# A change to a kernel

A Trainium2 kernel in Tile for eight cores. Each change is traced through the code before it is run; then its result is given, and at the end why.

## The inputs

From the reference program:

~~~python
kernel_name = 'mk_decoder_postln_d1_seqx_r4_13d3c4'
~~~

The reference program's inputs, by name, type and shape, before any split over the cores:

~~~text
x: bfloat16 [4, 1024, 256]
ctx_1024: bfloat16 [4, 154, 256]
L0_attn_A_log: bfloat16 [64]
L0_attn_B: bfloat16 [64, 256]
L0_attn_C: bfloat16 [256, 64]
L0_attn_D: bfloat16 [256]
L0_attn_delta: bfloat16 [256]
L0_attn_gamma: bfloat16 [256]
L0_attn_beta: bfloat16 [256]
L0_attn_freq_align: bfloat16 [256]
L0_attn_reward: bfloat16 [256]
L0_xattn_Wq: bfloat16 [256, 256]
L0_xattn_Wkv: bfloat16 [256, 512]
L0_xattn_Wout: bfloat16 [256, 256]
L0_xattn_bout: bfloat16 [256]
L0_ffn_w1_w: bfloat16 [1024, 256]
L0_ffn_w1_s: bfloat16 [1024]
L0_ffn_w2_w: bfloat16 [1024, 256]
L0_ffn_w2_s: bfloat16 [1024]
L0_ffn_h1_w: bfloat16 [1024, 1024]
L0_ffn_h1_s: bfloat16 [1024]
L0_ffn_h2_w: bfloat16 [1024, 1024]
L0_ffn_h2_s: bfloat16 [1024]
L0_ffn_w3_w: bfloat16 [256, 1024]
L0_ffn_w3_s: bfloat16 [256]
~~~

## The kernel

This version passes the check below. Parts that the changes do not touch are left out, as marked.

~~~python
import numpy as np
import ml_dtypes
import concourse.tile as tile
from concourse import bass, mybir
from concourse.kernels.custom_comms.mesh import (
    tile_mesh_allgather_device,
    tile_mesh_alltoall_device,
)
ACT = mybir.ActivationFunctionType
ALU = mybir.AluOpType
F32 = mybir.dt.float32
BF = mybir.dt.bfloat16
ALL = ("core_a", "core_b", "hbm")
GROUPS = [list(range(8))]
P = 128
EPS = 1e-5
SAFE = 240.0
def input_shard_spec():
    return {
        "ctx_1024": (("core_a", "core_b"), None, None),
        "L0_attn_C": (ALL, None),
        "L0_attn_D": (ALL,),
# ... lines 23 to 30 left out
def kernel(tc, ins, outs):
# ... lines 32 to 42 left out
    mask_d = nc.inline_tensor(mask_np.astype(bf16), "mask_c")
    qtk_np = np.stack([256 * np.arange(4)[None, :] + 2 * k + r for r in range(2)], 1).astype(np.float32)
    qtk_d = nc.inline_tensor(qtk_np, "qtk_c")
    hm_d = nc.inline_tensor((k // 16 == np.arange(6)[None, :]).astype(np.float32), "hm_c")
    hmk_np = np.stack(
        [(6 * g + k // 16 == np.arange(16)[None, :]) & (k < (96, 96, 64)[g]) for g in range(3)], 1
    ).astype(np.float32)
    hmk_d = nc.inline_tensor(hmk_np.astype(bf16), "hmk_c")
    from contextlib import ExitStack
    with ExitStack() as st:
        cp = st.enter_context(tc.sbuf_pool(name="const", bufs=1))
        wp = st.enter_context(tc.sbuf_pool(name="work", bufs=4))
        ps = st.enter_context(tc.psum_pool(name="ps", bufs=2))
        ssm = ExitStack()
        sp_ = ssm.enter_context(tc.sbuf_pool(name="ssm", bufs=1))
        alog = cp.tile([64, 1], BF, name="alog")
        nc.sync.dma_start(out=alog[:], in_=ins["L0_attn_A_log"][:].unsqueeze(1))
        dl0 = cp.tile([64, 1], BF, name="dl0")
        nc.scalar.dma_start(out=dl0[:], in_=ins["L0_attn_delta"][0:1].partition_broadcast(64))
        u = sp_.tile([P, 4, 8, 32], BF, name="u")
        va = cp.tile([P, 9, 16, 17], BF, name="va")
        vr = cp.tile([P, 4, 4, 17], BF, name="vr")
        cxT = cp.tile([P, 2, 160], BF, name="cxT")
        lb = [cp.tile([P, 2, 2, 256], BF, name=f"lb{i}") for i in range(2)]
        xv = x[:, :, bass.ds(pid * 32, 32)].rearrange("b (c p) d -> p (b c) d", p=P)
        uv = u[:].rearrange("p b c d -> p (b c) d")
        nc.sync.dma_start(out=uv[:, 0:16], in_=xv[:, 0:16])
        nc.gpsimd.dma_start(out=uv[:, 16:32], in_=xv[:, 16:32])
        ctn = cp.tile([32, 65], BF, name="ctn")
        nc.scalar.dma_start(out=ctn[:, 0:64], in_=ins["L0_attn_C"][:, :])
        nc.sync.dma_start(out=ctn[:, 64:65], in_=ins["L0_attn_D"][:].unsqueeze(1))
        fq = cp.tile([32, 1], BF, name="fq")
        nc.scalar.dma_start(out=fq[:], in_=ins["L0_attn_freq_align"][:].unsqueeze(1))
        rw = cp.tile([1, 32], BF, name="rw")
        nc.sync.dma_start(out=rw[:], in_=ins["L0_attn_reward"][:].unsqueeze(0))
        wtmp = cp.tile([1, 1], F32, name="wtmp")
        nc.vector.memset(wtmp[:], 0.0)
        nc.scalar.activation(out=wtmp[:], in_=wtmp[:], func=ACT.Exp)
        expo = sp_.tile([64, 256], F32, name="expo")
        nc.gpsimd.iota(expo[:, 0:128], [[-1, 128]], base=127, channel_multiplier=0, allow_small_or_imprecise_dtypes=True)
        nc.gpsimd.iota(expo[:, 128:256], [[1, 128]], base=1, channel_multiplier=0, allow_small_or_imprecise_dtypes=True)
        ident = cp.tile([P, P], BF, name="ident")
        nc.gpsimd.memset(ident[:], 1.0)
        nc.gpsimd.affine_select(
            out=ident[:], in_=ident[:], pattern=[[-1, P]], compare_op=ALU.is_equal, fill=0.0, base=0, channel_multiplier=1
        )
        rt = sp_.tile([65, 256], BF, name="rt")
        nc.vector.memset(rt[:], 0.0)
        nc.vector.memset(rt[64:65, 127:128], 1.0)
        e0 = sp_.tile([1, P], BF, name="e0")
        nc.vector.memset(e0[:], 0.0)
        nc.vector.memset(e0[:, 0:1], 1.0)
        rrow = sp_.tile([1, 2, 4, 8, 16], BF, name="rrow")
        nc.vector.memset(rrow[:], 0.0)
        hc = sp_.tile([64, 4, 8, 32], BF, name="hc")
        nc.vector.memset(hc[:], 0.0)
        RG = [96, 96, 64]
        wkp = cp.tile([P, 2, 3, P], BF, name="wkp")
        wqp = cp.tile([P, 2, 3, P], BF, name="wqp")
        kbias = cp.tile([P, 3], F32, name="kbias")
        nc.vector.memset(wkp[:], 0.0)
        nc.vector.memset(wqp[:], 0.0)
        nc.vector.memset(kbias[:], 0.0)
        nc.vector.memset(kbias[96:97, :], 1.0)
        nc.vector.memset(cxT[:], 0.0)
        nc.vector.memset(va[:, :, :, 16:17], 1.0)
        nc.vector.memset(vr[:], 0.0)
        for z_ in lb:
            nc.vector.memset(z_[:, :, :, 0:64], 0.0)
        gam = cp.tile([P, 256], BF, name="gam")
        nc.scalar.dma_start(out=gam[:], in_=ins["L0_attn_gamma"][:].partition_broadcast(P))
        bet = cp.tile([P, 256], BF, name="bet")
        nc.sync.dma_start(out=bet[:], in_=ins["L0_attn_beta"][:].partition_broadcast(P))
        xb = cp.tile([P, 8, 256], BF, name="xb")
        nc.sync.dma_start(
            out=xb[:],
            in_=x[bass.ds(bidx, 1), :, :].rearrange("o (c p) d -> p (o c) d", p=P),
        )
        w1n = cp.tile([P, 256], BF, name="w1n")
        nc.sync.dma_start(out=w1n[:], in_=ins["L0_ffn_w1_w"][:, :])
        w2n = cp.tile([P, 256], BF, name="w2n")
        nc.sync.dma_start(out=w2n[:], in_=ins["L0_ffn_w2_w"][:, :])
        h1n = cp.tile([P, 8, P], BF, name="h1n")
        nc.sync.dma_start(out=h1n[:], in_=ins["L0_ffn_h1_w"].rearrange("(o p) i -> p o i", p=P))
        h2n = cp.tile([P, 8, P], BF, name="h2n")
        nc.sync.dma_start(out=h2n[:], in_=ins["L0_ffn_h2_w"].rearrange("(o p) i -> p o i", p=P))
        w3n = cp.tile([P, 2, P], BF, name="w3n")
        nc.sync.dma_start(out=w3n[:], in_=ins["L0_ffn_w3_w"].rearrange("(o p) i -> p o i", p=P))
        s3 = cp.tile([P, 256], BF, name="s3")
        nc.sync.dma_start(out=s3[:], in_=ins["L0_ffn_w3_s"][:].partition_broadcast(P))
        wkv = cp.tile([P, 2, 512], BF, name="wkv")
        nc.sync.dma_start(out=wkv[:], in_=ins["L0_xattn_Wkv"].rearrange("(k p) o -> p k o", p=P))
        wq = cp.tile([P, 2, 256], BF, name="wq")
        nc.sync.dma_start(out=wq[:], in_=ins["L0_xattn_Wq"].rearrange("(k p) o -> p k o", p=P))
        cx = cp.tile([P, 2, 256], BF, name="cx")
        nc.sync.dma_start(out=cx[:, 0, :], in_=ctx[0, 0:128, :])
        nc.sync.dma_start(out=cx[0:26, 1, :], in_=ctx[0, 128:154, :])
        qtk = cp.tile([P, 4], F32, name="qtk")
        nc.gpsimd.dma_start(out=qtk[:], in_=qtk_d[:, bass.ds(par, 1), :].rearrange("k o t -> k (o t)"))
        hmk = cp.tile([P, 3, 16], BF, name="hmk")
        nc.gpsimd.dma_start(out=hmk[:], in_=hmk_d[:])
        hm = cp.tile([P, 6], F32, name="hm")
        nc.gpsimd.dma_start(out=hm[:], in_=hm_d[:])
        mask = cp.tile([P, 64], BF, name="mask")
        nc.sync.dma_start(out=mask[:], in_=mask_d[:, bass.ds(par, 1), :].rearrange("k o t -> k (o t)"))
        wo = cp.tile([P, 2, 256], BF, name="wo")
        nc.sync.dma_start(out=wo[:], in_=ins["L0_xattn_Wout"].rearrange("(k p) o -> p k o", p=P))
        bo = cp.tile([1, 256], BF, name="bo")
        nc.sync.dma_start(out=bo[:], in_=ins["L0_xattn_bout"][:].unsqueeze(0))
        sc = {}
        for nm in ("w1_s", "w2_s", "h1_s", "h2_s"):
            s = cp.tile([P, 8], BF, name="s" + nm)
            nc.sync.dma_start(out=s[:], in_=ins["L0_ffn_" + nm].rearrange("(o p) -> p o", p=P))
            sc[nm] = s
        la = cp.tile([64, 1], F32, name="la")
        nc.scalar.activation(out=la[:], in_=alog[:], func=ACT.Exp)
        nc.vector.scalar_tensor_tensor(out=la[:], in0=la[:], scalar=-1.0, in1=dl0[:], op0=ALU.mult, op1=ALU.mult)
        nc.scalar.activation(out=rt[0:64, 0:128], in_=expo[:, 0:128], func=ACT.Exp, scale=la[:, 0:1])
        wt = sp_.tile([64, P], BF, name="wt")
        a128 = cp.tile([64, 1], F32, name="a128")
        nc.scalar.activation(out=a128[:], in_=la[:], func=ACT.Exp, scale=128.0)
        nc.scalar.activation(out=wt[:], in_=expo[:, 128:256], func=ACT.Exp, scale=la[:, 0:1])
        nc.vector.tensor_scalar(out=ctn[:], in0=ctn[:], scalar1=fq[:, 0:1], scalar2=None, op0=ALU.mult)
        cps = ps.tile([65, 32], BF, name="cps", tag="mm")
        nc.tensor.transpose(cps[:], ctn[:], ident[0:32, 0:32])
        ctf = cp.tile([65, 32], BF, name="ctf")
        nc.vector.tensor_copy(out=ctf[:], in_=cps[:])
        vps = ps.tile([P, 64], BF, name="vps", tag="mm")
        nc.tensor.transpose(vps[:], rt[0:64, 0:128], ident[0:64, 0:64])
        vw = sp_.tile([P, 64], BF, name="vw")
        nc.vector.tensor_copy(out=vw[:], in_=vps[:])
        sps = ps.tile([64, 2, 512], F32, name="sps", tag="S")
        for h in range(2):
            nc.tensor.matmul(
                sps[:, h, :], vw[:], u[:, 2 * h : 2 * h + 2, :, :].rearrange("p b c d -> p (b c d)"),
                start=True, stop=True,
            )
        for b in range(4):
            nc.gpsimd.tensor_copy(out=rrow[:, :, b, 0, :], in_=rw[:].rearrange("o (h d) -> o h d", h=2))
        tt = sp_.tile([P, 32, P], BF, name="tt")
        for g in range(8):
            tp = ps.tile([P, 16, 32], F32, name="tp", tag=("mm", "pv")[g % 2])
            for i in range(16):
                p = g * 16 + i
                nc.tensor.matmul(tp[:, i, :], rt[:, 127 - p : 255 - p], ctf[:], start=True, stop=True)
            dst = tt[:, :, g * 16 : g * 16 + 16].rearrange("q d p -> q p d")
            if g in (2, 4, 6):
                nc.vector.tensor_copy(out=dst, in_=tp[:])
            else:
                nc.scalar.copy(out=dst, in_=tp[:])
        hst = sp_.tile([64, 8, 4, 32], F32, name="hst")
        sv = sps[:].rearrange("n h (b c d) -> n (h b) c d", b=2, c=8)
        for c in range(1, 8):
            if c == 1:
                nc.vector.tensor_copy(out=hst[:, c], in_=sv[:, :, 0, :])
            else:
                nc.vector.scalar_tensor_tensor(
                    out=hst[:, c], in0=hst[:, c - 1], scalar=a128[:, 0:1],
                    in1=sv[:, :, c - 1, :], op0=ALU.mult, op1=ALU.add,
                )
            hci = nc.gpsimd.tensor_tensor(
                out=hc[:, :, c, :], in0=hst[:, c], in1=ctf[0:64].unsqueeze(1).to_broadcast([64, 4, 32]), op=ALU.mult
            )
        snd = sp_.tile([P, 8, 8, 32], BF, name="snd")
        sw = snd[:].rearrange("p (b r) c d -> p r b c d", r=2)
        for dh in range(2):
            yps = ps.tile([P, 32, 16], F32, name="yps", tag="S")
            nc.tensor.matmul(
                yps[:].rearrange("p c d -> p (c d)"), e0[:],
                rrow[:, dh].rearrange("o b c d -> o (b c d)"), start=True, stop=True,
            )
            for d in range(16):
                nc.tensor.matmul(
                    yps[:, :, d], tt[:, dh * 16 + d, :],
                    u[:, :, :, dh * 16 + d].rearrange("p b c -> p (b c)"),
                    start=False, stop=True, skip_group_check=True,
                )
            nc.tensor.matmul(
                yps[:], wt[:],
                hc[:, :, :, dh * 16 : dh * 16 + 16].rearrange("n b c d -> n (b c) d"),
                start=False, stop=True, skip_group_check=True,
            )
            yv = yps[:].rearrange("p (b c) d -> p b c d", c=8)
            nc.vector.tensor_copy(out=sw[:, 0, :, :, dh * 16 : dh * 16 + 16], in_=yv)
            nc.scalar.copy(out=sw[:, 1, :, :, dh * 16 : dh * 16 + 16], in_=yv)
        with tc.issue_after(hci.ins):
            for wp_, w_ in ((wkp, wkv), (wqp, wq)):
                for g in range(3):
                    nc.gpsimd.tensor_copy(out=wp_[:, :, g, 0 : RG[g]], in_=w_[:, :, 96 * g : 96 * g + RG[g]])
            for i in range(4):
                xc = xb[:, 2 * i : 2 * i + 2, :]
                nc.gpsimd.tensor_tensor(out=xc, in0=xc, in1=bet[:].unsqueeze(1).to_broadcast([P, 2, 256]), op=ALU.add)
        rcv = cp.tile([P, 8, 8, 32], BF, name="rcv")
        tile_mesh_alltoall_device(
            tc, rcv[:].rearrange("p r c d -> p r (c d)"), snd[:].rearrange("p r c d -> p r (c d)"),
            replica_groups=GROUPS,
        )
        ssm.close()
        fp = st.enter_context(tc.sbuf_pool(name="ffn", bufs=2))
        wTa = cp.tile([P, 512], BF, name="wTa")
        wTb = cp.tile([P, 1024], BF, name="wTb")
        wTc = cp.tile([P, 1280], BF, name="wTc")
        tp = ps.tile([P, 4, P], BF, name="wtp", tag="mm")
        for i in range(4):
            nc.tensor.transpose(tp[:, i, :], (w1n, w2n)[i // 2][:, (i % 2) * P : (i % 2) * P + P], ident[:])
        nc.vector.tensor_copy(out=wTa[:], in_=tp[:].rearrange("p a b -> p (a b)"))
        for src, dst in ((h1n, wTb), (h2n, wTc)):
            tp = ps.tile([P, 8, P], BF, name="wtp", tag="mm")
            for i in range(8):
                nc.tensor.transpose(tp[:, i, :], src[:, i, :], ident[:])
            nc.vector.tensor_copy(out=dst[:, 0:1024], in_=tp[:].rearrange("p a b -> p (a b)"))
        tp = ps.tile([P, 2, P], BF, name="wtp", tag="mm")
        for i in range(2):
            nc.tensor.transpose(tp[:, i, :], w3n[:, i, :], ident[:])
        nc.vector.tensor_tensor(out=wTc[:, 1024:1280], in0=tp[:].rearrange("p a b -> p (a b)"), in1=s3[:], op=ALU.mult)
        wAa = cp.tile([P, 8, 512], BF, name="wAa")
        wAb = cp.tile([P, 8, 1024], BF, name="wAb")
        wAc = cp.tile([P, 8, 1280], BF, name="wAc")
        for src, dst in ((wTa, wAa), (wTb, wAb), (wTc, wAc)):
            tile_mesh_allgather_device(tc, dst[:], src[:], "R p f -> S p R f", replica_groups=GROUPS)
        def w_lhsT(nm, kb, o):
            if nm == "w1_w":
                return wAa[:, o, kb * P : kb * P + P]
            if nm == "w2_w":
                return wAa[:, o, 256 + kb * P : 256 + kb * P + P]
            return (wAb if nm == "h1_w" else wAc)[:, kb, o * P : o * P + P]
        s1h = cp.tile([P, 8], F32, name="s1h")
        nc.gpsimd.tensor_scalar(out=s1h[:], in0=sc["w1_s"][:], scalar1=0.5, scalar2=None, op0=ALU.mult)
        s12 = cp.tile([P, 8], F32, name="s12")
        nc.gpsimd.tensor_tensor(out=s12[:], in0=s1h[:], in1=sc["w2_s"][:], op=ALU.mult)
        for nm in ("h1_s", "h2_s"):
            sf = cp.tile([P, 8], F32, name="f" + nm)
            nc.gpsimd.tensor_copy(out=sf[:], in_=sc[nm][:])
            sc[nm] = sf
        nhalf = cp.tile([P, 8], F32, name="nhalf")
        nc.gpsimd.memset(nhalf[:], -0.5)
        ones1 = cp.tile([1, P], BF, name="ones1")
        nc.gpsimd.memset(ones1[:], 1.0)
        zrow = cp.tile([1, 512], BF, name="zrow")
        nc.gpsimd.memset(zrow[:], 0.0)
        def ln_stats(src_list, n, name):
            mv = wp.tile([P, n, 2], F32, name="mv" + name, tag="mv")
            for i, s in enumerate(src_list):
                stt = wp.tile([P, 6], F32, name="st", tag="st")
                nc.vector.bn_stats(out=stt[:], in_=s)
                nc.vector.bn_aggr(out=mv[:, i, :], in_=stt[:])
            rs = wp.tile([P, n], F32, name="rs" + name, tag="rs")
            nc.vector.tensor_scalar(out=rs[:], in0=mv[:, :, 1], scalar1=EPS, scalar2=None, op0=ALU.add)
            nc.gpsimd.tensor_tensor(out=rs[:], in0=rs[:], in1=nhalf[:, 0:n], op=ALU.pow)
            return mv, rs
        def neg_mr(mv, rs, n):
            nm_ = wp.tile([P, n], F32, name="nmr", tag="nmr")
            nc.vector.scalar_tensor_tensor(
                out=nm_[:], in0=mv[:, :, 0], scalar=-1.0, in1=rs[:], op0=ALU.mult, op1=ALU.mult
            )
            return nm_
        kT = cp.tile([P, 3, 1184], BF, name="kT")
        qT = cp.tile([P, 3, 512], BF, name="qT")
        qm = cp.tile([P, 16, 512], BF, name="qm")
        kx = cp.tile([P, 3, 2], F32, name="kx")
        qx = cp.tile([P, 3, 2], F32, name="qx")
        tp = ps.tile([P, 2, 160], BF, name="ctp", tag="mm")
        for kb in range(2):
            nc.tensor.transpose(tp[:, kb, 0:128], cx[:, 0, kb * P : kb * P + P], ident[:])
            nc.tensor.transpose(tp[:, kb, 128:154], cx[0:26, 1, kb * P : kb * P + P], ident[0:26, 0:26])
        nc.scalar.copy(out=cxT[:, :, 0:154], in_=tp[:, :, 0:154])
        for g in range(3):
            pc = ps.tile([P, 160], F32, name="pc", tag="mm")
# ... lines 311 to 313 left out
        pv0 = ps.tile([P, 256], F32, name="pv0", tag="mm")
        for kb in range(2):
            nc.tensor.matmul(pv0[:], cxT[:, kb, 0:128], wkv[:, kb, 256:512], start=kb == 0, stop=kb == 1)
        nc.scalar.copy(out=va[:, 8, :, 0:16], in_=pv0[:].rearrange("p (h d) -> p h d", h=16))
        prv = ps.tile([32, 256], F32, name="prv", tag="mm")
        for kb in range(2):
            nc.tensor.matmul(prv[:], cxT[:, kb, 128:160], wkv[:, kb, 256:512], start=kb == 0, stop=kb == 1)
        rstage = cp.tile([32, 16, 17], BF, name="rstage")
        nc.gpsimd.memset(rstage[:], 0.0)
        nc.gpsimd.memset(rstage[0:26, :, 16:17], 1.0)
        nc.scalar.copy(out=rstage[:, :, 0:16], in_=prv[:].rearrange("p (h d) -> p h d", h=16))
# ... lines 325 to 329 left out
        x1T = cp.tile([P, 2, 1024], BF, name="x1T")
        xoT = cp.tile([P, 2, 512], BF, name="xoT")
        z = cp.tile([P, 8, 256], BF, name="z")
        def scale_rows(dst, src, mv, rs, i):
            nc.vector.tensor_scalar(
                out=dst, in0=src, scalar1=mv[:, i, 0:1], scalar2=rs[:, i : i + 1], op0=ALU.subtract, op1=ALU.mult
            )
        def ln_first(hh):
            return ln_stats([rcv[:, :, 4 * hh + i, :] for i in range(4)], 4, "a")
        def ln_second(hh, st_):
            mv, rs = st_
            tt_ = (nc.vector, nc.gpsimd)[hh].tensor_tensor
            if hh:
                nmr = neg_mr(mv, rs, 4)
            for p2 in range(2):
                zz = z[:, 4 * hh + 2 * p2 : 4 * hh + 2 * p2 + 2, :]
                for i in range(2):
                    c, k_ = 4 * hh + 2 * p2 + i, 2 * p2 + i
                    zc = z[:, c, :].rearrange("p (r d) -> p r d", r=8)
                    if hh:
                        nc.scalar.activation(
                            out=zc, in_=rcv[:, :, c, :], func=ACT.Identity,
                            scale=rs[:, k_ : k_ + 1], bias=nmr[:, k_ : k_ + 1],
                        )
                    else:
                        scale_rows(zc, rcv[:, :, c, :], mv, rs, k_)
                tt_(out=zz, in0=zz, in1=gam[:].unsqueeze(1).to_broadcast([P, 2, 256]), op=ALU.mult)
                tt_(out=zz, in0=zz, in1=xb[:, 4 * hh + 2 * p2 : 4 * hh + 2 * p2 + 2, :], op=ALU.add)
            return ln_stats([z[:, 4 * hh + i, :] for i in range(4)], 4, "b")
        def x1_rows(hh, st_):
            mv, rs = st_
            for p2 in range(2):
                s = 2 * hh + p2
                for i in range(2):
                    scale_rows(z[:, 2 * s + i, :], z[:, 2 * s + i, :], mv, rs, 2 * p2 + i)
                tp = ps.tile([P, 2, 256], BF, name="xtp", tag="mm")
                for i in range(2):
                    for kb in range(2):
                        nc.tensor.transpose(
                            tp[:, kb, i * P : (i + 1) * P], z[:, 2 * s + i, kb * P : (kb + 1) * P], ident[:]
                        )
                nc.scalar.copy(out=x1T[:, :, 256 * s : 256 * s + 256], in_=tp[:])
                if hh == 0:
                    nc.vector.tensor_copy(
                        out=xoT[:, :, 128 * s : 128 * s + 128], in_=tp[:, :, bass.ds(par, 128, step=2)]
                    )
                else:
                    nc.gpsimd.tensor_copy(
                        out=xoT[:, :, 128 * s : 128 * s + 128], in_=x1T[:, :, bass.ds(par + 256 * s, 128, step=2)]
                    )
        def project(hh):
            k0, q0 = 512 * hh, 256 * hh
            for g in range(3):
                pk = ps.tile([P, 512], F32, name="pk", tag=("S", "mm")[hh])
                for kb in range(2):
                    nc.tensor.matmul(pk[:], wkp[:, kb, g, :], x1T[:, kb, k0 : k0 + 512], start=kb == 0, stop=kb == 1)
                nc.scalar.activation(
                    out=kT[:, g, 160 + k0 : 672 + k0], in_=pk[:], func=ACT.Identity, bias=kbias[:, g : g + 1]
                )
                pq = ps.tile([P, 256], F32, name="pq", tag=("pv", "mm")[hh])
                for kb in range(2):
                    nc.tensor.matmul(pq[:], wqp[:, kb, g, :], xoT[:, kb, q0 : q0 + 256], start=kb == 0, stop=kb == 1)
                nc.scalar.copy(out=qT[:, g, q0 : q0 + 256], in_=pq[:])
                nh = (6, 6, 4)[g]
                na = (2, 2, 1)[g] if hh == 0 else 0
                for i in range(nh - na, nh):
                    nc.scalar.activation(
                        out=qm[:, 6 * g + i, q0 : q0 + 256], in_=pq[:], func=ACT.Copy, scale=hm[:, i : i + 1]
                    )
                for i in range(nh - na):
                    nc.vector.tensor_scalar(
                        out=qm[:, 6 * g + i, q0 : q0 + 256], in0=qT[:, g, q0 : q0 + 256],
                        scalar1=hm[:, i : i + 1], scalar2=None, op0=ALU.mult,
                    )
        def maxima(hh, g):
            q0 = 256 * hh
            nc.vector.tensor_reduce(
                out=kx[:, g, hh : hh + 1], in_=kT[:, g, 672 * hh : 672 * hh + 672 - 160 * hh],
                axis=mybir.AxisListType.X, op=ALU.max, apply_absolute_value=True,
            )
            nc.vector.tensor_reduce(
                out=qx[:, g, hh : hh + 1], in_=qT[:, g, q0 : q0 + 256], axis=mybir.AxisListType.X,
                op=ALU.max, apply_absolute_value=True,
            )
        def bound():
            kxm = cp.tile([P, 3], F32, name="kxm")
            nc.vector.tensor_reduce(out=kxm[:], in_=kx[:], axis=mybir.AxisListType.X, op=ALU.max)
            nc.vector.tensor_scalar(out=kxm[:], in0=kxm[:], scalar1=1e15, scalar2=None, op0=ALU.min)
            qxm = cp.tile([P, 3], F32, name="qxm")
            nc.vector.tensor_reduce(out=qxm[:], in_=qx[:], axis=mybir.AxisListType.X, op=ALU.max)
            prod = cp.tile([P, 3], BF, name="prod")
            nc.vector.scalar_tensor_tensor(
                out=prod[:], in0=qxm[:], scalar=1e15, in1=kxm[:], op0=ALU.min, op1=ALU.mult
            )
            bp = ps.tile([1, 16], F32, name="bp", tag="mm")
            for g in range(3):
                nc.tensor.matmul(bp[:], prod[:, g : g + 1], hmk[:, g, :], start=g == 0, stop=g == 2)
            bmx = cp.tile([1, 1], F32, name="bmx")
            nc.vector.tensor_reduce(out=bmx[:], in_=bp[:], axis=mybir.AxisListType.X, op=ALU.max)
            flag = cp.tile([1, 1], mybir.dt.int32, name="flag")
            nc.vector.tensor_scalar(out=flag[:], in0=bmx[:], scalar1=SAFE, scalar2=None, op0=ALU.is_gt)
            return flag
        def values(hh):
            for c in range(4 * hh, 4 * hh + 4):
                pvv = ps.tile([P, 256], F32, name="pvv", tag="mm")
                for kb in range(2):
                    nc.tensor.matmul(
                        pvv[:], x1T[:, kb, c * P : c * P + P], wkv[:, kb, 256:512], start=kb == 0, stop=kb == 1
                    )
                nc.scalar.copy(out=va[:, c, :, 0:16], in_=pvv[:].rearrange("p (h d) -> p h d", h=16))
        NPB = 3
        zb = []
        for i in range(NPB):
            zb.append(cp.tile([P, 2, 512], BF, name=f"pb{i}"))
        x2 = cp.tile([P, 4, 256], BF, name="x2")
        x2T = cp.tile([P, 2, 512], BF, name="x2T")
        fin = cp.tile([P, 4, 256], BF, name="fin")
        prem = cp.tile([P, 4, 512], BF, name="prem")
        def leftover(H, gp):
            sp = ps.tile([P, 2, 256], F32, name="spr", tag="S")
            for a_ in range(2):
                for i in range(4):
                    h = 4 * (2 * gp + a_) + i
                    nc.tensor.matmul(
                        sp[32 * i : 32 * i + 32, a_, :], kT[:, h // 6, 128:160], qm[:, h, 256 * H : 256 * H + 256],
                        start=True, stop=True, tile_position=(0, 32 * i),
                    )
            nc.scalar.activation(
                out=prem[:, 2 * gp : 2 * gp + 2, 256 * H : 256 * H + 256], in_=sp[:], func=ACT.Exp, scale=0.25
            )
        cnt = [0]
        lcnt = [0]
        pvs = []
        last_exp = [None]
        def attention(H):
            ttag = ("mm", "S")[H]
            pv = []
            def open_pv():
                for i in range(2):
                    bank = ps.tile([P, 512], F32, name=f"pv{i}", tag="pv")
                    nc.tensor.matmul(bank[:, 0:272], zrow[:, 0:128], zrow[:, 0:272], start=True, stop=True)
                    pv.append(bank[:, 0:272].rearrange("p (h e) -> p h e", h=16))
                    banks.append(bank)
                pvs.append(pv)
            banks = []
            q0 = 256 * H
            nfull = 4 * H
            blocks = [8] + list(range(nfull)) + [nfull]
            pieces = [blocks[i : i + 2] for i in range(0, len(blocks), 2)]
            def keys(c, h):
                o = 0 if c == 8 else 160 + c * P
                return kT[:, h // 6, o : o + P]
            def queries(h, a, b):
                return qm[:, h, q0 + a : q0 + b]
            def acc(sl, h, p_, c):
                nc.tensor.matmul(pv[sl][:, h, :], p_, va[:, c, h, :], start=False, stop=True, skip_group_check=True)
            m1 = mask[:].unsqueeze(1).to_broadcast([P, 2, 64])
            for hp in range(8):
                h0 = 2 * hp
                for piece in pieces + [None]:
                    sp = ps.tile([P, 2, 512], F32, name="sp", tag="S")
                    if piece is None:
                        pb = lb[lcnt[0] % 2]
                        lcnt[0] += 1
                    else:
                        pb = zb[cnt[0] % NPB]
                        cnt[0] += 1
                    for j in range(2):
# ... lines 498 to 504 left out
                        else:
                            for i, o in ((3, 0), (2, 64), (1, 192)):
# ... lines 507 to 509 left out
                                )
                    if piece is None:
                        ei = nc.scalar.activation(
                            out=pb[:, :, :, 64:256], in_=sp[:, :, 0:384].rearrange("p j (a c) -> p j a c", a=2),
                            func=ACT.Exp, scale=0.25,
                        )
                        for a_, o in ((0, 64), (0, 128), (1, 64)):
                            nc.vector.tensor_tensor(
                                out=pb[:, :, a_, o : o + 64], in0=pb[:, :, a_, o : o + 64], in1=m1, op=ALU.mult
                            )
                    else:
                        n = 256 * len(piece)
                        ei = nc.scalar.activation(out=pb[:, :, 0:n], in_=sp[:, :, 0:n], func=ACT.Exp, scale=0.25)
                        if piece[-1] == nfull:
                            o = 256 * (len(piece) - 1)
                            nc.vector.tensor_tensor(
                                out=pb[:, :, o : o + 64], in0=pb[:, :, o : o + 64], in1=m1, op=ALU.mult
                            )
                    last_exp[0] = ei.ins
                    if not pv:
                        yield
                        open_pv()
                    if H == 9:
                        warm = pb[:, 1, 0:240] if piece is not None else pb[:, 1, 0, 0:240]
                        for i in range(2):
                            nc.tensor.matmul(
                                banks[i][:, 272:512], ident[:], warm, start=True, stop=True, skip_group_check=True
                            )
                    for j in range(2):
                        h = h0 + j
                        if piece is not None:
                            for bi, c in enumerate(piece):
                                for sl in range(2):
                                    o = 256 * bi + 128 * sl
                                    acc(sl, h, pb[:, j, o : o + 128], c)
                        else:
                            acc(1, h, pb[:, j, 0, 0:128], nfull + 3)
                            acc(1, h, pb[:, j, 0, 128:256], nfull + 2)
                            acc(0, h, pb[:, j, 1, 0:128], nfull + 1)
                            acc(1, h, pb[:, j, 1, 128:256], nfull + 1)
                    if piece is None and hp in (2, 4):
                        leftover(H, hp // 2 - 1)
                    yield
            for sl in range(2):
                s = 2 * H + sl
                for g in range(4):
                    nc.tensor.matmul(
                        pv[sl][:, 4 * g : 4 * g + 4, :].rearrange("p h e -> p (h e)"),
                        prem[:, g, s * P : s * P + P],
                        vr[:, g].rearrange("p i e -> p (i e)"), start=False, stop=True, skip_group_check=True,
                    )
            for sl in range(2):
                s = 2 * H + sl
                rc = wp.tile([P, 16], F32, name="rc", tag="rc")
                nc.vector.reciprocal(out=rc[:], in_=pv[sl][:, :, 16])
                o_ = wp.tile([P, 256], BF, name="o_", tag="o_")
# ... lines 566 to 569 left out
                otp = ps.tile([P, 2, P], BF, name="otp", tag=ttag)
                for kb in range(2):
                    nc.tensor.transpose(otp[:, kb, :], o_[:, kb * P : kb * P + P], ident[:])
                oT = wp.tile([P, 2, P], BF, name="oT", tag="oT")
                nc.vector.tensor_copy(out=oT[:], in_=otp[:])
                pr2 = ps.tile([P, 256], F32, name="pr2", tag=ttag)
# ... lines 576 to 588 left out
                xtp = ps.tile([P, 2, P], BF, name="x2p", tag=ttag)
# ... lines 590 to 593 left out
        def guard(flag):
            fv = nc.values_load(flag[0:1, 0:1], min_val=0, max_val=1)
            with tc.If(fv > 0):
                kio = fp.tile([P, 1024], F32, name="kio", tag="stg", bufs=1)
# ... lines 598 to 603 left out
                with tc.For_i(0, 16, 1) as hv:
                    gv = hv // 6
                    def flat(ap):
                        return ap.rearrange("p o q -> p (o q)")
                    def keys(a, b):
                        return flat(kT[:, bass.ds(gv, 1), a:b])
                    def qh(a, b):
                        return flat(qm[:, bass.ds(hv, 1), a:b])
                    def acc(sl, p_, c):
                        nc.tensor.matmul(
                            flat(pv[sl][:, bass.ds(hv, 1), :]), p_, flat(va[:, c, bass.ds(hv, 1), :]),
                            start=False, stop=True, skip_group_check=True,
                        )
                    mall = wp.tile([P, 4, 2], F32, name="mall", tag="mall", bufs=1)
                    for s in range(4):
                        sm = ps.tile([P, 2, 512], F32, name="sm", tag="S")
# ... lines 620 to 624 left out
                        mk = fp.tile([P, 1024], F32, name="mk", tag="mk", bufs=1)
# ... lines 626 to 634 left out
                        sx = ps.tile([P, 160], F32, name="sx", tag="mm")
# ... lines 636 to 639 left out
                    mneg = wp.tile([P, 4], BF, name="mneg", tag="mneg", bufs=1)
# ... lines 641 to 643 left out
                    mt = ps.tile([1, 512], F32, name="mt", tag="mm")
# ... lines 645 to 647 left out
                    sp = ps.tile([P, 2, 512], F32, name="sp", tag="S")
# ... lines 649 to 676 left out
        def ffn(H):
            tags = ("mm",) if H == 0 else ("mm", "pv", "S")
            tc_ = [0]
            def tag():
                tc_[0] += 1
                return tags[tc_[0] % len(tags)]
            xs = x2T[:, :, 256 * H : 256 * H + 256]
            h0 = fp.tile([P, 8, 256], BF, name="h0", tag="h0")
            for o in range(8):
                ab = ps.tile([P, 2, 256], F32, name="ab", tag=tag())
# ... lines 687 to 691 left out
                th = fp.tile([P, 256], F32, name="th", tag="th")
                nc.scalar.activation(out=th[:], in_=ab[:, 0, :], func=ACT.Tanh, scale=s1h[:, o : o + 1])
                t1 = fp.tile([P, 256], F32, name="t1", tag="t1")
# ... lines 695 to 702 left out
            for nm, snm in (("h1_w", "h1_s"), ("h2_w", "h2_s")):
                hn = fp.tile([P, 8, 256], BF, name="h" + nm, tag="h" + nm, bufs=1)
                staged = H == 0 and nm == "h1_w"
                if staged:
                    stg = fp.tile([P, 8, 256], F32, name="stg", tag="stg", bufs=1)
                for o in range(8):
                    pp = ps.tile([P, 256], F32, name="pp", tag=tag())
# ... lines 710 to 726 left out
            for sl in range(2):
                s = 2 * H + sl
                pf = ps.tile([P, 256], F32, name="pf", tag=tag())
# ... lines 730 to 733 left out
                for kb in range(2):
                    nc.tensor.matmul(
                        pf[:, kb * P : kb * P + P], x2T[:, kb, s * P : s * P + P], ident[:],
                        start=False, stop=True, skip_group_check=True,
                    )
                lns.append((s, pf) + ln_stats([pf[:]], 1, "d"))
                if sl == 0:
                    yield
            for s, pf, mv, rs in lns:
                nc.vector.tensor_scalar(
                    out=fin[:, s, :], in0=pf[:], scalar1=mv[:, 0, 0:1], scalar2=rs[:, 0:1],
                    op0=ALU.subtract, op1=ALU.mult,
                )
                yield
        def gather(s):
            fall = fp.tile([P, 8, 256], BF, name=f"fall{s}", tag="fall", bufs=2)
            tile_mesh_allgather_device(tc, fall[:], fin[:, s, :], "R p f -> S p R f", replica_groups=GROUPS)
            fv_ = fall[:].rearrange("p (b r) d -> p b (r d)", r=2)
            for i, eng in enumerate((nc.sync, nc.scalar)):
                eng.dma_start(out=outv[s][:, 2 * i : 2 * i + 2], in_=fv_[:, 2 * i : 2 * i + 2])
        sa0 = ln_first(0)
        sa1 = ln_first(1)
        sb0 = ln_second(0, sa0)
        x1_rows(0, sb0)
        project(0)
        values(0)
        att0 = attention(0)
        for i in range(3):
            next(att0)
        sb1 = ln_second(1, sa1)
        x1_rows(1, sb1)
        for i in range(3, 6):
            next(att0)
        project(1)
        for g in range(3):
            maxima(0, g)
        for i in range(6, 10):
            next(att0)
        for g in range(3):
            maxima(1, g)
        flag = bound()
        values(1)
        for i in range(10, 17):
            next(att0)
        guard(flag)
        att1 = attention(1)
        next(att1)
        for _ in att0:
            pass
        f0 = ffn(0)
        n0 = 0
        for i in range(32):
            next(att1)
            if i >= 4 and n0 < 16 and (i % 2 == 1 or i > 20):
                next(f0)
                n0 += 1
        next(f0)
        for _ in att1:
            next(f0)
        for _ in f0:
            pass
# ... lines 795 to 804 left out
~~~

## The check

Each version is built for the chip and then run in the instruction-level simulator with its race detector on. The run must end, and the outputs must be finite and agree with the reference within bounds. A version can fail by a data race, a semaphore race, a deadlock, NaN or inf, wrong values, a read of memory that it has not written, or a refusal by the build. The simulator fills memory that was never written with NaN and refuses most reads of bytes that still belong to an earlier tile. Tile gives a tile its slot at its first write; tiles of one tag take their slots in the order in which the code first writes them, while other ready work may be reordered; a deadlock over slots is found when the kernel is built. The race detector takes semaphore waits and drains, with what follows from them, as order. Queue order serves between TensorE's matmuls and transposes, except in the row-tile case below; on another engine it does not order a compute instruction's write after an earlier compute instruction's read, whatever the distance. It also counts as data races, when nothing orders them, two engines on one PSUM bank and 32-partition quadrant, reads included; two matmuls from different row tiles of one tiling mode into one bank and quadrant; and two Pool instructions in which different Q7 cores both read or both write the same 16 partitions, the cores being counted from each operand's start partition. A wait on an engine's compute instruction covers its earlier compute instructions. Most reads of SBUF or PSUM bytes last written under another tensor's name are refused, padding included.

## Change 1, to the kernel above

~~~diff
--- before.py
+++ after.py
@@ -64,16 +64,16 @@
         vr = cp.tile([P, 4, 4, 17], BF, name="vr")
         cxT = cp.tile([P, 2, 160], BF, name="cxT")
         lb = [cp.tile([P, 2, 2, 256], BF, name=f"lb{i}") for i in range(2)]
+        ctn = cp.tile([32, 65], BF, name="ctn")
+        fq = cp.tile([32, 1], BF, name="fq")
+        rw = cp.tile([1, 32], BF, name="rw")
         xv = x[:, :, bass.ds(pid * 32, 32)].rearrange("b (c p) d -> p (b c) d", p=P)
         uv = u[:].rearrange("p b c d -> p (b c) d")
-        nc.sync.dma_start(out=uv[:, 0:16], in_=xv[:, 0:16])
         nc.gpsimd.dma_start(out=uv[:, 16:32], in_=xv[:, 16:32])
-        ctn = cp.tile([32, 65], BF, name="ctn")
         nc.scalar.dma_start(out=ctn[:, 0:64], in_=ins["L0_attn_C"][:, :])
         nc.sync.dma_start(out=ctn[:, 64:65], in_=ins["L0_attn_D"][:].unsqueeze(1))
-        fq = cp.tile([32, 1], BF, name="fq")
         nc.scalar.dma_start(out=fq[:], in_=ins["L0_attn_freq_align"][:].unsqueeze(1))
-        rw = cp.tile([1, 32], BF, name="rw")
+        nc.sync.dma_start(out=uv[:, 0:16], in_=xv[:, 0:16])
         nc.sync.dma_start(out=rw[:], in_=ins["L0_attn_reward"][:].unsqueeze(0))
         wtmp = cp.tile([1, 1], F32, name="wtmp")
         nc.vector.memset(wtmp[:], 0.0)
@@ -100,15 +100,6 @@
         wkp = cp.tile([P, 2, 3, P], BF, name="wkp")
         wqp = cp.tile([P, 2, 3, P], BF, name="wqp")
         kbias = cp.tile([P, 3], F32, name="kbias")
-        nc.vector.memset(wkp[:], 0.0)
-        nc.vector.memset(wqp[:], 0.0)
-        nc.vector.memset(kbias[:], 0.0)
-        nc.vector.memset(kbias[96:97, :], 1.0)
-        nc.vector.memset(cxT[:], 0.0)
-        nc.vector.memset(va[:, :, :, 16:17], 1.0)
-        nc.vector.memset(vr[:], 0.0)
-        for z_ in lb:
-            nc.vector.memset(z_[:, :, :, 0:64], 0.0)
         gam = cp.tile([P, 256], BF, name="gam")
         nc.scalar.dma_start(out=gam[:], in_=ins["L0_attn_gamma"][:].partition_broadcast(P))
         bet = cp.tile([P, 256], BF, name="bet")
@@ -170,7 +161,17 @@
         vps = ps.tile([P, 64], BF, name="vps", tag="mm")
         nc.tensor.transpose(vps[:], rt[0:64, 0:128], ident[0:64, 0:64])
         vw = sp_.tile([P, 64], BF, name="vw")
-        nc.vector.tensor_copy(out=vw[:], in_=vps[:])
+        vwi = nc.vector.tensor_copy(out=vw[:], in_=vps[:])
+        with tc.issue_after(vwi.ins):
+            nc.vector.memset(wkp[:], 0.0)
+            nc.vector.memset(wqp[:], 0.0)
+            nc.vector.memset(kbias[:], 0.0)
+            nc.vector.memset(kbias[96:97, :], 1.0)
+            nc.vector.memset(cxT[:], 0.0)
+            nc.vector.memset(va[:, :, :, 16:17], 1.0)
+            nc.vector.memset(vr[:], 0.0)
+            for z_ in lb:
+                nc.vector.memset(z_[:, :, :, 0:64], 0.0)
         sps = ps.tile([64, 2, 512], F32, name="sps", tag="S")
         for h in range(2):
             nc.tensor.matmul(
@@ -204,7 +205,7 @@
                 out=hc[:, :, c, :], in0=hst[:, c], in1=ctf[0:64].unsqueeze(1).to_broadcast([64, 4, 32]), op=ALU.mult
             )
         snd = sp_.tile([P, 8, 8, 32], BF, name="snd")
-        sw = snd[:].rearrange("p (b r) c d -> p r b c d", r=2)
+        sw = snd[:].rearrange("p (b r) c d -> p b r c d", r=2)
         for dh in range(2):
             yps = ps.tile([P, 32, 16], F32, name="yps", tag="S")
             nc.tensor.matmul(
@@ -217,14 +218,17 @@
                     u[:, :, :, dh * 16 + d].rearrange("p b c -> p (b c)"),
                     start=False, stop=True, skip_group_check=True,
                 )
-            nc.tensor.matmul(
+            ymi = nc.tensor.matmul(
                 yps[:], wt[:],
                 hc[:, :, :, dh * 16 : dh * 16 + 16].rearrange("n b c d -> n (b c) d"),
                 start=False, stop=True, skip_group_check=True,
             )
             yv = yps[:].rearrange("p (b c) d -> p b c d", c=8)
-            nc.vector.tensor_copy(out=sw[:, 0, :, :, dh * 16 : dh * 16 + 16], in_=yv)
-            nc.scalar.copy(out=sw[:, 1, :, :, dh * 16 : dh * 16 + 16], in_=yv)
+            for i, cpy in enumerate((nc.vector.tensor_copy, nc.scalar.copy)):
+                cpy(
+                    out=sw[:, 2 * i : 2 * i + 2, :, :, dh * 16 : dh * 16 + 16],
+                    in_=yv[:, 2 * i : 2 * i + 2].unsqueeze(2).to_broadcast([P, 2, 2, 8, 16]),
+                )
         with tc.issue_after(hci.ins):
             for wp_, w_ in ((wkp, wkv), (wqp, wq)):
                 for g in range(3):
@@ -237,24 +241,25 @@
             tc, rcv[:].rearrange("p r c d -> p r (c d)"), snd[:].rearrange("p r c d -> p r (c d)"),
             replica_groups=GROUPS,
         )
-        ssm.close()
-        fp = st.enter_context(tc.sbuf_pool(name="ffn", bufs=2))
         wTa = cp.tile([P, 512], BF, name="wTa")
         wTb = cp.tile([P, 1024], BF, name="wTb")
         wTc = cp.tile([P, 1280], BF, name="wTc")
-        tp = ps.tile([P, 4, P], BF, name="wtp", tag="mm")
-        for i in range(4):
-            nc.tensor.transpose(tp[:, i, :], (w1n, w2n)[i // 2][:, (i % 2) * P : (i % 2) * P + P], ident[:])
-        nc.vector.tensor_copy(out=wTa[:], in_=tp[:].rearrange("p a b -> p (a b)"))
-        for src, dst in ((h1n, wTb), (h2n, wTc)):
-            tp = ps.tile([P, 8, P], BF, name="wtp", tag="mm")
-            for i in range(8):
-                nc.tensor.transpose(tp[:, i, :], src[:, i, :], ident[:])
-            nc.vector.tensor_copy(out=dst[:, 0:1024], in_=tp[:].rearrange("p a b -> p (a b)"))
-        tp = ps.tile([P, 2, P], BF, name="wtp", tag="mm")
-        for i in range(2):
-            nc.tensor.transpose(tp[:, i, :], w3n[:, i, :], ident[:])
-        nc.vector.tensor_tensor(out=wTc[:, 1024:1280], in0=tp[:].rearrange("p a b -> p (a b)"), in1=s3[:], op=ALU.mult)
+        with tc.issue_after(ymi.ins):
+            tp = ps.tile([P, 4, P], BF, name="wtp", tag="mm")
+            for i in range(4):
+                nc.tensor.transpose(tp[:, i, :], (w1n, w2n)[i // 2][:, (i % 2) * P : (i % 2) * P + P], ident[:])
+            nc.vector.tensor_copy(out=wTa[:], in_=tp[:].rearrange("p a b -> p (a b)"))
+            for src, dst in ((h1n, wTb), (h2n, wTc)):
+                tp = ps.tile([P, 8, P], BF, name="wtp", tag="mm")
+                for i in range(8):
+                    nc.tensor.transpose(tp[:, i, :], src[:, i, :], ident[:])
+                nc.vector.tensor_copy(out=dst[:, 0:1024], in_=tp[:].rearrange("p a b -> p (a b)"))
+            tp = ps.tile([P, 2, P], BF, name="wtp", tag="mm")
+            for i in range(2):
+                nc.tensor.transpose(tp[:, i, :], w3n[:, i, :], ident[:])
+            nc.vector.tensor_tensor(out=wTc[:, 1024:1280], in0=tp[:].rearrange("p a b -> p (a b)"), in1=s3[:], op=ALU.mult)
+        ssm.close()
+        fp = st.enter_context(tc.sbuf_pool(name="ffn", bufs=2))
         wAa = cp.tile([P, 8, 512], BF, name="wAa")
         wAb = cp.tile([P, 8, 1024], BF, name="wAb")
         wAc = cp.tile([P, 8, 1280], BF, name="wAc")
@@ -377,30 +382,30 @@
                     nc.gpsimd.tensor_copy(
                         out=xoT[:, :, 128 * s : 128 * s + 128], in_=x1T[:, :, bass.ds(par + 256 * s, 128, step=2)]
                     )
-        def project(hh):
+        def project(hh, g):
             k0, q0 = 512 * hh, 256 * hh
-            for g in range(3):
-                pk = ps.tile([P, 512], F32, name="pk", tag=("S", "mm")[hh])
-                for kb in range(2):
-                    nc.tensor.matmul(pk[:], wkp[:, kb, g, :], x1T[:, kb, k0 : k0 + 512], start=kb == 0, stop=kb == 1)
+            pk = ps.tile([P, 512], F32, name="pk", tag="mm" if hh or g else "S")
+            for kb in range(2):
+                nc.tensor.matmul(pk[:], wkp[:, kb, g, :], x1T[:, kb, k0 : k0 + 512], start=kb == 0, stop=kb == 1)
+            nc.scalar.activation(
+                out=kT[:, g, 160 + k0 : 672 + k0], in_=pk[:], func=ACT.Identity, bias=kbias[:, g : g + 1]
+            )
+            pq = ps.tile([P, 256], F32, name="pq", tag="mm")
+            for kb in range(2):
+                nc.tensor.matmul(pq[:], wqp[:, kb, g, :], xoT[:, kb, q0 : q0 + 256], start=kb == 0, stop=kb == 1)
+            nc.scalar.copy(out=qT[:, g, q0 : q0 + 256], in_=pq[:])
+            nh = (6, 6, 4)[g]
+            na = (2, 2, 1)[g] if hh == 0 else 0
+            for i in range(nh - na, nh):
                 nc.scalar.activation(
-                    out=kT[:, g, 160 + k0 : 672 + k0], in_=pk[:], func=ACT.Identity, bias=kbias[:, g : g + 1]
-                )
-                pq = ps.tile([P, 256], F32, name="pq", tag=("pv", "mm")[hh])
-                for kb in range(2):
-                    nc.tensor.matmul(pq[:], wqp[:, kb, g, :], xoT[:, kb, q0 : q0 + 256], start=kb == 0, stop=kb == 1)
-                nc.scalar.copy(out=qT[:, g, q0 : q0 + 256], in_=pq[:])
-                nh = (6, 6, 4)[g]
-                na = (2, 2, 1)[g] if hh == 0 else 0
-                for i in range(nh - na, nh):
-                    nc.scalar.activation(
-                        out=qm[:, 6 * g + i, q0 : q0 + 256], in_=pq[:], func=ACT.Copy, scale=hm[:, i : i + 1]
-                    )
-                for i in range(nh - na):
-                    nc.vector.tensor_scalar(
-                        out=qm[:, 6 * g + i, q0 : q0 + 256], in0=qT[:, g, q0 : q0 + 256],
-                        scalar1=hm[:, i : i + 1], scalar2=None, op0=ALU.mult,
-                    )
+                    out=qm[:, 6 * g + i, q0 : q0 + 256], in_=pq[:], func=ACT.Copy, scale=hm[:, i : i + 1]
+                )
+            for i in range(nh - na):
+                mi = nc.vector.tensor_scalar(
+                    out=qm[:, 6 * g + i, q0 : q0 + 256], in0=qT[:, g, q0 : q0 + 256],
+                    scalar1=hm[:, i : i + 1], scalar2=None, op0=ALU.mult,
+                )
+            return mi.ins
         def maxima(hh, g):
             q0 = 256 * hh
             nc.vector.tensor_reduce(
@@ -469,9 +474,7 @@
                     bank = ps.tile([P, 512], F32, name=f"pv{i}", tag="pv")
                     nc.tensor.matmul(bank[:, 0:272], zrow[:, 0:128], zrow[:, 0:272], start=True, stop=True)
                     pv.append(bank[:, 0:272].rearrange("p (h e) -> p h e", h=16))
-                    banks.append(bank)
                 pvs.append(pv)
-            banks = []
             q0 = 256 * H
             nfull = 4 * H
             blocks = [8] + list(range(nfull)) + [nfull]
@@ -529,12 +532,6 @@
                     if not pv:
                         yield
                         open_pv()
-                    if H == 9:
-                        warm = pb[:, 1, 0:240] if piece is not None else pb[:, 1, 0, 0:240]
-                        for i in range(2):
-                            nc.tensor.matmul(
-                                banks[i][:, 272:512], ident[:], warm, start=True, stop=True, skip_group_check=True
-                            )
                     for j in range(2):
                         h = h0 + j
                         if piece is not None:
@@ -755,19 +752,26 @@
         sa1 = ln_first(1)
         sb0 = ln_second(0, sa0)
         x1_rows(0, sb0)
-        project(0)
+        mi = project(0, 0)
         values(0)
         att0 = attention(0)
-        for i in range(3):
+        next(att0)
+        next(att0)
+        project(0, 1)
+        next(att0)
+        with tc.issue_after(mi):
+            sb1 = ln_second(1, sa1)
+        next(att0)
+        project(0, 2)
+        next(att0)
+        x1_rows(1, sb1)
+        for i in range(5, 7):
             next(att0)
-        sb1 = ln_second(1, sa1)
-        x1_rows(1, sb1)
-        for i in range(3, 6):
-            next(att0)
-        project(1)
+        for g in range(3):
+            project(1, g)
         for g in range(3):
             maxima(0, g)
-        for i in range(6, 10):
+        for i in range(7, 10):
             next(att0)
         for g in range(3):
             maxima(1, g)
~~~

### Trace

1. The diff, in order.
 - a: `ctn`, `fq` and `rw` are declared earlier. On the sync queue the `uv[:, 0:16]` load moves behind the `ctn[:, 64:65]` load.
 - b: the memsets of `wkp`, `wqp`, `kbias`, `cxT`, `va`, `vr` and `lb` move after the copy into `vw`, under `tc.issue_after(vwi.ins)`.
 - c: `sw` becomes `p b r c d`, and the two evacuations of `yps` (tag S) split by b, with a broadcast over r.
 - d: the `wtp` transposes (tag mm) go under `issue_after(ymi.ins)`, and `ssm.close()` and pool `ffn` come after them.
 - e: `project` takes g. `pk` is in S only for hh=0, g=0, else in mm; `pq` is always in mm. The last vector instruction is returned.
 - f: `banks` and the `H == 9` block go.
 - g: the driver interleaves `project(0, 1)`, `project(0, 2)`, `ln_second(1, sa1)` and `x1_rows(1, sb1)` with `att0`.

2. Hunk a. A tile gets its slot at its first write, so moving `cp.tile` calls writes nothing. `u` is filled by two loads on disjoint ranges 0:16 and 16:32, both still ahead of the `sps` matmuls. `ctn` is still loaded before its `tensor_scalar`, and `rw` before the `rrow` copies. Closed.

3. Hunk b. Does any reader now come before its memset? The lines between the old and the new place load weights, build `la`, `rt`, `wt` and `ctn`, and transpose; none names a moved buffer. The first later users are the Pool copies into `wkp` and `wqp` (after `hci`), `cxT` at the context copy, `kbias` at the context-key activation out of `pc`, `va[:, 8, :, 0:16]` at `pv0`, `vr` at the DMAs out of `rstage` and `lb` in attention. All follow in code, so Tile's RAW and WAW tracking orders them. `kbias[96:97]` still follows the full clear.
 The added edges run from `vwi`, which depends on `vps`, then `rt`, `la` and `alog`. No moved memset feeds those, so no cycle forms. `rt`, `e0`, `rrow` and `hc` keep their memsets in place.

4. Hunk c, indices. `snd` is [P,8,8,32]; slot index is 2b+r. Vector (i=0) writes b=0,1 with r=0,1, slots 0 to 3. Scalar (i=1) writes b=2,3, slots 4 to 7. Two dh trips cover d 0:16 and 16:32. All 8 slots × 8 × 32 are written before the all-to-all. The value at (b,r,c,d) is `yv[b,c,d]` for both r, exactly the old content.

5. Hunk c, operand legality. Input is `yv[:, 2i:2i+2].unsqueeze(2)` expanded to [P,2,2,8,16]: free pairs [128,2], [0,2], [16,8], [1,16]. That is four free dims. Can an engine take it? The Trainium skill's SBUF page says that an operand is a start address with step/count pairs in a 4-D layout, the partitions being a separate channel count, so four pairs have room. The skill's page on DVE scalar operands names a narrower Vector layout (`s3s3d3_tt`, three 3-D patterns), and neither page says which one ACTIVATE or the copy uses. In memory c and d are contiguous (8 × 16 = 128), so the stream is also [128,2], [0,2], [1,128], three pairs. The output has steps 512, 256, 32, 1 with counts 2, 2, 8, 16, and folds to [32,32], [1,16]. Either engine can hold these folded forms; whether the builder folds them is not printed, which leaves a small residue of risk.
 Vector and Scalar both read PSUM and write bf16 to SBUF, which is legal. Both read one bank of `yps`; the two accesses sit on one tile, so Tile serializes them by bank.

6. Hunk d. `ymi` holds the last dh's final matmul, so the tensor edges point from code-earlier work to the transposes. That work needs `hc`, `tt`, `u` and `wt`, none of which needs a `wtp` tile. The mm order is unchanged: `tp` of g=0,2,4,6, then four `wtp` tiles, then `ctp`. The vector copies free the `wtp` slots and carry no edge, since the block's edges act only on the engine of `ymi`. Does the late close harm `snd`? No: closing later keeps the ssm bytes longer, and `wTa`, `wTb` and `wTc` lie in `cp`. `ffn` tiles still open after the close, so reuse waits on the releases.

7. Hunk e, PSUM. S takes 2 slots of 2 banks, mm 2 of 1 and pv 2 of 1: 8 banks. `pk` is [P,512] F32, one bank, so it fits mm; `pq` takes half a bank. Once `att0` opens its pair of pv banks, a `pq` in pv would wait for the end of `att0`; the new tag avoids that. For g=1: `pk` takes an mm slot and is freed by the Identity activation; `pq` takes the next and is freed by `qT` and two `qm` activations. Neither waits on a later mm tile. `na` is 2,2,1 against `nh` 6,6,4, so the vector loop runs 4,4,3 trips (6,6,4 for hh=1), and `mi` always exists.

8. Hunk g, reads against writes. For H=0 the blocks are [8, 0]: one piece plus None per head pair.
 - Next 1 computes the scores of hp 0; next 2 opens pv and accumulates; next 3 is None of hp 0. Heads 0 and 1 need group 0, which `project(0, 0)` gives.
 - Nexts 4 and 5 are hp 1, and 6 and 7 are hp 2, up to head 5, still group 0.
 - Next 7 also calls `leftover(0, 0)`: h = 0..7, so groups 0 and 1. `project(0, 1)` came before next 3.
 - Next 8 starts hp 3, head 6, group 1.
 - Next 11 calls `leftover(0, 1)`, heads 8 to 15, groups 1 and 2; `project(0, 2)` came before next 5.
 - Next 14 starts head 12, group 2.

9. Trip totals: 1+1, then `project(0, 1)`, 1, 1, `project(0, 2)`, 1, then range(5,7) gives 7, range(7,10) gives 10 and range(10,17) gives 17, as before. `maxima(0, g)` follows all three `project(0, g)` calls, and `maxima(1, g)` follows `project(1, g)`. `project(1, g)` reads x1T columns 512:1024, written by `x1_rows(1)` just ahead; its kT columns 672:1184 lie outside what `att0` reads (up to 672).

10. `issue_after(mi)` around `ln_second(1, sa1)`. `mi` is the last group-0 vector mask, earlier in code, depending on `sb0`, not on `sb1`. Work tags `mv` and `rs` have four slots: sa0, sa1, sb0 and sb1 fill exactly four, in the same order as before. The loop drops no wait; Pool and Scalar parts of `ln_second` keep only data order.

11. Hunk f. H takes 0 and 1, so the block never ran; `banks` had no other printed use. Lines of attention, ffn, guard and input_shard_spec are left out, and the verdict does not rest on them.

12. Weighing. Riskiest access: group 1 read by `leftover(0, 0)` in the seventh trip; `project(0, 1)` before the third `next(att0)` closes it. The slot order stays acyclic, since `pq` no longer competes with `att0` for pv. The residue is the four-dim broadcast copy of `yps`. The forecast is a pass.

Verdict before the run: it passes the check (chance of passing: 84 in 100).

### Result

The version passed the check.

## Why change 1 passed

A near version deadlocked:

~~~text
concourse.bass_interp.DeadlockException: Deadlock detected!
Tile pq_700 (needed by I-701, InstMatmult from kernel.py::395) is waiting for a slot of tag 'pv' of pool 'ps' (bufs=2); all of that tag's slots are held by pv0_684, pv1_686.
If the tiles on a line above must be live at the same time, raise bufs= for their tag or give some of them another tag.
Core 0, ins I-702, InstMatmult from kernel.py::395 deadlocked waiting for instruction I-701, InstMatmult from kernel.py::395 to start in instruction I-702
Core 0, ins I-703, InstTensorCopy from kernel.py::396 deadlocked waiting for instruction I-702, InstMatmult from kernel.py::395 to complete in instruction I-703
[cut]
~~~

From that version to this one:

~~~diff
--- before.py
+++ after.py
@@ -385,5 +385,5 @@
         def project(hh, g):
             k0, q0 = 512 * hh, 256 * hh
-            pk = ps.tile([P, 512], F32, name="pk", tag=("S", "mm")[hh])
+            pk = ps.tile([P, 512], F32, name="pk", tag="mm" if hh or g else "S")
             for kb in range(2):
                 nc.tensor.matmul(pk[:], wkp[:, kb, g, :], x1T[:, kb, k0 : k0 + 512], start=kb == 0, stop=kb == 1)
@@ -391,5 +391,5 @@
                 out=kT[:, g, 160 + k0 : 672 + k0], in_=pk[:], func=ACT.Identity, bias=kbias[:, g : g + 1]
             )
-            pq = ps.tile([P, 256], F32, name="pq", tag=("pv", "mm")[hh])
+            pq = ps.tile([P, 256], F32, name="pq", tag="mm")
             for kb in range(2):
                 nc.tensor.matmul(pq[:], wqp[:, kb, g, :], xoT[:, kb, q0 : q0 + 256], start=kb == 0, stop=kb == 1)
~~~

The place most easily broken is PSUM tag `pv`. Splitting `project` by g puts `project(0, 1)` after the second `next(att0)`, and `project(0, 2)` two trips later. By then `open_pv()` has run: it first-writes `pv0` and `pv1`, which take both slots of `pv` and stay held until `att0` has done its last accumulation and normalisation, at the end of the generator.

The line that keeps it right is `pq = ps.tile([P, 256], F32, name="pq", tag="mm")`. An `mm` slot is freed by short evacuations, the `qT` copy and the `qm` activations, so `pq` waits on nothing in `att0`'s tail.

The near version kept `tag=("pv", "mm")[hh]`. Its message names the pair: `pq_700` waits for a slot of `pv`, held by `pv0_684` and `pv1_686`. Later head pairs of `att0` need the `qT` and `qm` groups made from that very `pq`, and only after them can the two banks go: a cycle. The rule, that a tile of a tag waits until a slot is released, comes from the message and the code's `bufs=2`.

The change of `pk` to `mm` for g above 0 is not named by the message; that it was needed for correctness is not run. Before the change, all three groups were projected before `att0` began, which protected the old tag.

The trace in hindsight. The forecast was right. Step 7 decided it: it names the pv pair opened by `att0` and the new `mm` tag, and step 8 supplies the other half of the cycle, group 1 first needed in the seventh trip and group 2 in the eleventh. Recounted: two trips of hp 0 plus the extra yield give 3, each later pair gives 2, so hp 3 starts at trip 8 and the `leftover` calls fall in trips 7 and 11, as stated.

In step 6, too, the statement that the block's edges act only on the engine of `ymi` holds, and four `wtp` tiles are allocated.

The pass settles step 5's doubt about the broadcast copies for the build and simulator; the chip is not run.

To carry over. When a projection is moved into the middle of a generator that holds PSUM accumulators, check the tag of each tile it allocates against the tags whose slots those accumulators hold until the generator ends, and whether the generator needs that projection's result to finish.
